# A change to a kernel

A Trainium2 kernel in raw Bass for eight cores. Each change is traced through the code before it is run; then its result is given, and at the end why.

## The inputs

From the reference program:

~~~python
kernel_name = 'mk_seq_postln_d1_jaxref_1024_b21275'
def setup_inputs(seed: int = 0):
    np.random.seed(seed)
    _w = jnp.asarray
    def _L0_attn_setup():
        import jax, jax.numpy as jnp
        import numpy as np
        B, S, D, K = (4, 4096, 1024, 64)
        key = jax.random.key(seed)
        kx, kq, kk, kv, ko = jax.random.split(key, 5)
        scale = 1.0 / np.sqrt(D)
        return {'x': jax.random.normal(kx, (B, S, D), dtype=jnp.float32), 'Wq': jax.random.uniform(kq, (K, D), dtype=jnp.float32, minval=-scale, maxval=scale), 'Wk': jax.random.uniform(kk, (K, D), dtype=jnp.float32, minval=-scale, maxval=scale), 'Wv': jax.random.uniform(kv, (K, D), dtype=jnp.float32, minval=-scale, maxval=scale), 'Wo': jax.random.uniform(ko, (D, K), dtype=jnp.float32, minval=-1.0 / np.sqrt(K), maxval=1.0 / np.sqrt(K))}
    _L0_attn_in = _L0_attn_setup()
    def _L0_ffn_setup():
        import jax, jax.numpy as jnp
        import numpy as np
        B, S, H, E, K, F = (4, 2048, 1024, 8, 512, 4096)
        key = jax.random.key(seed)
        k0, k1, k2, k3 = jax.random.split(key, 4)
        sc = lambda d: 1.0 / np.sqrt(d).astype(np.float32)
        return {'x': jax.random.normal(k0, (B, S, H), jnp.float32), 'Wg': jax.random.normal(k1, (E, H), jnp.float32) * sc(H), 'W1': jax.random.normal(k2, (E, H, F), jnp.float32) * sc(H), 'b1': jnp.zeros((E, F), jnp.float32), 'W2': jax.random.normal(k3, (E, F, H), jnp.float32) * sc(F), 'b2': jnp.zeros((E, H), jnp.float32)}
    _L0_ffn_in = _L0_ffn_setup()
    _d = {
        "L0_attn_x": _L0_attn_in["x"],
        "L0_attn_Wq": _L0_attn_in["Wq"],
        "L0_attn_Wk": _L0_attn_in["Wk"],
        "L0_attn_Wv": _L0_attn_in["Wv"],
        "L0_attn_Wo": _L0_attn_in["Wo"],
        "L0_ffn_Wg": _L0_ffn_in["Wg"],
        "L0_ffn_W1": _L0_ffn_in["W1"],
        "L0_ffn_b1": _L0_ffn_in["b1"],
        "L0_ffn_W2": _L0_ffn_in["W2"],
        "L0_ffn_b2": _L0_ffn_in["b2"],
    }
    _x0 = _d["L0_attn_x"]
    _d["L0_attn_x"] = jax.random.normal(jax.random.fold_in(jax.random.key(seed), 1), (8, 2048, 1024), dtype=_x0.dtype)
    del _x0
    return _d
~~~

## The kernel

This version passes the check below. Parts that the changes do not touch are left out, as marked.

~~~python
import numpy as np
import ml_dtypes
import concourse.bass as bass
import concourse.mybir as mybir
from concourse.bass_utils import run_bass_kernel_spmd
from contextlib import ExitStack
F32 = mybir.dt.float32
BF16 = mybir.dt.bfloat16
I32 = mybir.dt.int32
AF = mybir.ActivationFunctionType
ALU = mybir.AluOpType
IOA = bass.IndirectOffsetOnAxis
AX = mybir.AxisListType.X
S = 2048
D = 1024
HT = 8
E = 8
F = 4096
FT = 32
QD = 64
KSEL = 512
NCH = S // 128
NG = 4
NS = KSEL // 128
EPS = 1e-5
# ... lines 26 to 31 left out
AM_OFF = [0, 512, 896, 1152]
# ... lines 33 to 42 left out
def build_program():
    nc = bass.Bass("TRN2", target_bir_lowering=False)
    def din(name, shape, dt=F32):
        return nc.dram_tensor(name, shape, dt, kind="ExternalInput").ap()
    x_d = din("x", [S, D])
    xT_d = din("xT", [NG, 128, HT * 512])
    wkvq_d = din("wkvq", [128, HT * 192])
    woN_d = din("woN", [128, HT * QD])
    woT_d = din("woT", [QD, D])
    wg_d = din("wg", [128, HT * 32])
    w1_d = din("w1", [E, 8, 128, 4096])
    w2_d = din("w2", [E, 2, 4, 128, 4096])
# ... lines 55 to 61 stand in the diff
    x1bf = nc.dram_tensor("x1bf", [S, D], BF16, kind="Internal").ap()
    with ExitStack() as st_:
        def sb(name, shape, dt=F32):
            return st_.enter_context(nc.sbuf_tensor(name, shape, dt))
        def sem(name):
            return st_.enter_context(nc.semaphore(name))
        big0 = sb("big0", [128, FT * 512], BF16)
        ring = sb("ring", [128, RING, 4096], BF16)
        exT2 = [sb(f"exT{i}", [128, HT * KSEL], BF16) for i in range(2)]
# ... lines 71 to 75 left out
        slot = [ring[:, i, :].rearrange("p (j f) -> p j f", j=HT) for i in range(RING)]
        xTf = [big0[:, 8192 * i:8192 * (i + 1)].bitcast(F32).rearrange(
            "p (k t) -> p k t", k=HT) for i in range(2)]
        xTb = [exT2[i][:].rearrange("p (k t) -> p k t", k=HT) for i in range(2)]
        def two_slots(i):
            return ring[:, i:i + 2, :].rearrange("p s f -> p (s f)").bitcast(F32)
        xn = [outsb[:]] + [two_slots(i).rearrange("p (c d) -> p c d", d=D)
# ... lines 83 to 85 left out
        xsel = [t.bitcast(F32).rearrange("p (c d) -> p c d", d=D)
                for t in (exg[:].rearrange("p s d -> p (s d)"), exT2[0][:])]
        pre_f = two_slots(6)
# ... lines 89 to 95 stand in the diff
        Qb = [pre_b[0:QD, 2048 + 512 * i:2560 + 512 * i] for i in range(2)]
        woT_b = pre_b[0:QD, 3072:4096]
        pick_f = pick_a[:].rearrange("p c t -> p (c t)").bitcast(F32)
        exp_k = pick_f[0:QD, 0:512]
        exp_q = pick_f[0:QD, 512:1024]
        pre_g = two_slots(4)
        num_f = pre_g[0:QD + 1, 0:512]
        wg_f = pre_g[:, 512:768].rearrange("p (k e) -> p k e", k=HT)
        wg_c = pre_g[:, 768:1024].rearrange("p (k e) -> p k e", k=HT)
        mean_w = pre_g[:, 1024:1152]
        pre_h = pre_g[:, 1152:2560].bitcast(BF16)
        amb = pre_h[:, 0:1280]
        num_b = pre_h[0:QD, 1280:1792]
        kvt = pre_h[:, 1792:2312].rearrange("p (c m) -> p c m", c=4)
        sq_scr = sb("sq_scr", [128, D], BF16)
        state_f = sb("state_f", [QD, QD + 1])
        kv_b = sb("kv_b", [QD, QD + 1], BF16)
        wg_s = sb("wg_s", [128, 32])
        wg_m = sb("wg_m", [128, 32])
        gw_e = sb("gw_e", [QD + 1, 9])
# ... lines 116 to 119 left out
        rden = sb("rden", [128, NCH])
# ... lines 121 to 127 left out
        sums = sb("sums", [128, NCH, 2])
        ssq = sb("ssq", [128, NCH])
        mean1 = sb("mean1", [128, NCH])
        msq1 = sb("msq1", [128, NCH])
        var1 = sb("var1", [128, NCH])
        ln1 = sb("ln1", [128, NCH])
        rstd1 = sb("rstd1", [128, NCH])
# ... lines 135 to 155 left out
        gsum = sb("gsum", [128, NS])
        G2 = [sb(f"G{i}", [128, NS]) for i in range(2)]
        idx2 = [sb(f"idx{i}", [128, NS], I32) for i in range(2)]
# ... lines 159 to 165 stand in the diff
        same = cb[:, 640:768]
# ... lines 167 to 176 stand in the diff
        rstd2 = sb("rstd2", [128, NCH])
        shift2 = sb("shift2", [128, NCH])
        fin = e_sb[:].rearrange("p c e -> p (c e)")
        fin_st = fin[:, 0:48].rearrange("p (s v) -> p s v", s=NS)
        fin_mv = fin[:, 48:56].rearrange("p (s v) -> p s v", s=NS)
        fin_ln = fin[:, 56:60]
        fin_rstd = fin[:, 60:64]
        fin_shift = fin[:, 64:68]
# ... lines 185 to 200 stand in the diff
        s_woTb = sem("s_woTb")
        s_wgs = sem("s_wgs")
        s_wgm = sem("s_wgm")
        s_wgc = sem("s_wgc")
# ... lines 205 to 210 stand in the diff
        s_exp = sem("s_exp")
        s_vb = sem("s_vb")
        s_part = sem("s_part")
        s_feat = sem("s_feat")
        s_kvt = sem("s_kvt")
        s_kvts = sem("s_kvts")
        s_am = sem("s_am")
        s_amb = sem("s_amb")
        s_num = sem("s_num")
        s_numf = sem("s_numf")
        s_numb = sem("s_numb")
        s_st = sem("s_st")
        s_kvs = sem("s_kvs")
        s_gd = sem("s_gd")
        s_lgx = sem("s_lgx")
        s_del = sem("s_del")
        s_x1p = sem("s_x1p")
        s_sq = sem("s_sq")
        s_var = sem("s_var")
        s_ln = sem("s_ln")
        s_rstd = sem("s_rstd")
# ... lines 232 to 274 left out
        def _(sync):
            def load_xT(g):
                if g >= 2:
                    sync.wait_ge(s_gx, g - 1)
                sync.dma_start(out=xTf[g % 2].rearrange("p k t -> p (k t)"),
                               in_=xT_d[g]).then_inc(s_xT[g], 16)
            def load_xn(g):
                sync.dma_start(
# ... lines 283 to 291 stand in the diff
            load_xT(3)
            load_xn(2)
            load_xn(3)
            for g in range(NG):
                sync.wait_ge(s_norm, 4 * (g + 1))
                sync.dma_start(
                    out=x1acc[512 * g:512 * (g + 1), :].rearrange("(c p) d -> p c d", p=128),
                    in_=xn[g]).then_inc(s_x1st, 16)
# ... lines 300 to 311 left out
        def _(gpsimd):
            def wload(gi):
                e, k = divmod(gi, NPC)
                if gi >= RING:
                    gpsimd.wait_ge(s_tffn, piece_done(gi - RING))
                src = w1_d[e, k] if k < 8 else w2_d[e, (k - 8) // 4, (k - 8) % 4]
                gpsimd.dma_start(out=ring[:, gi % RING, :],
                                 in_=src).then_inc(s_wld[gi % RING], 16)
# ... lines 320 to 333 left out
            def scatter_adds(e):
# ... lines 335 to 337 left out
                for sN in range(NS):
                    gpsimd.indirect_dma_start(
                        x1acc, IOA(idx2[e % 2][:, sN:sN + 1], 0),
                        outsb[:, sN, :], None,
                        compute_op=ALU.add,
                    ).then_inc(s_gsc, 16)
            gpsimd.wait_ge(s_woT, 16)
# ... lines 345 to 351 stand in the diff
                                         rstd1[:, c:c + 1], nmr1[:, c:c + 1],
                                         ALU.mult, ALU.add).then_inc(s_norm, 1)
                gpsimd.wait_ge(s_norm, 4 * (g + 1))
# ... lines 355 to 365 stand in the diff
            wload(7)
            gpsimd.wait_ge(s_x1st, 16 * NG)
            for gi in range(8, RING):
                wload(gi)
            for gi in range(RING, E * NPC):
                e, k = divmod(gi - RING, NPC)
                wload(gi)
# ... lines 373 to 391 left out
                    outsb[:, sN, :], None,
                ).then_inc(s_fout, 16)
# ... lines 394 to 470 stand in the diff
                                       amb[:, AM_OFF[j]:AM_OFF[j] + n],
# ... lines 472 to 500 stand in the diff
            for r in range(ROUNDS):
                tensor.wait_ge(s_cnt, r + 1)
# ... lines 503 to 509 left out
            tensor.transpose(bank[2][:, 0:128], slot_t, identf).then_inc(s_slotT, 1)
            def t_dispatch(e):
                tensor.wait_ge(s_pick, e + 1)
                for c in range(NCH):
                    mm = tensor.matmul(ps_gd, pick_a[:, c, :],
                                       pay[:, c, :, :].rearrange("p s v -> p (s v)"),
                                       start=(c == 0), stop=(c == NCH - 1))
                mm.then_inc(s_disp, 1)
            def t_exT(e, sN):
# ... lines 519 to 525 left out
                mm.then_inc(s_ext, 1)
# ... lines 527 to 529 left out
            for e in range(E):
# ... lines 531 to 533 left out
                for g8 in range(8):
# ... lines 535 to 538 left out
                    for jj in range(4):
# ... lines 540 to 549 left out
                        mm.then_inc(s_tffn, 1)
# ... lines 551 to 553 left out
                for hh in range(2):
                    for q in range(4):
# ... lines 556 to 559 left out
                        for i in range(NS):
# ... lines 561 to 565 left out
                            for f in range(8):
                                mm = tensor.matmul(PS4[sN][:],
# ... lines 568 to 570 left out
                            if q == 3:
                                mm = tensor.matmul(PS4[sN][:], ones_b[:],
                                                   b2bf2[e % 2][0:1, 512 * hh:512 * (hh + 1)],
                                                   start=False, stop=True)
                                mm.then_inc(s_tffn, 1)
                        if q < 3:
                            mm.then_inc(s_tffn, 1)
# ... lines 578 to 580 left out
        def _(vector):
            vcnt = [0]
            def vg(ins):
# ... lines 584 to 598 stand in the diff
                vector.scalar_tensor_tensor(Qb[g % 2], exp_q, 1.0, bank[1][0:QD, :],
                                            ALU.min, ALU.max).then_inc(s_feat, 1)
            def stats_a(g):
                cs = slice(4 * g, 4 * g + 4)
                vg(vector.tensor_tensor(mean1[:, cs], sums[:, cs, 0], sums[:, cs, 1], ALU.add))
                vg(vector.tensor_scalar_mul(mean1[:, cs], mean1[:, cs], 1.0 / D))
                vg(vector.tensor_tensor(msq1[:, cs], mean1[:, cs], mean1[:, cs], ALU.mult))
                vector.wait_ge(s_sq, 4 * g + 4)
                vector.scalar_tensor_tensor(var1[:, cs], ssq[:, cs], 1.0 / D, msq1[:, cs],
                                            ALU.mult, ALU.subtract).then_inc(s_var, 1)
            def stats_b(g):
                cs = slice(4 * g, 4 * g + 4)
                vector.wait_ge(s_rstd, g + 1)
                vector.scalar_tensor_tensor(nmr1[:, cs], mean1[:, cs], -1.0, rstd1[:, cs],
                                            ALU.mult, ALU.mult).then_inc(s_nmr, 1)
                vg(vector.tensor_tensor(
                    lg[:, cs, :], lgx[:, cs, :],
                    rstd1[:, cs].unsqueeze(2).broadcast_to((128, 4, E)), ALU.mult))
                vg(vector.reduce_max(lmax[:, cs].unsqueeze(2), lg[:, cs, :], AX))
                vector.tensor_tensor(
                    lg[:, cs, :], lg[:, cs, :],
                    lmax[:, cs].unsqueeze(2).broadcast_to((128, 4, E)),
                    ALU.subtract).then_inc(s_lgm, 1)
            def stats_c(g):
                cs = slice(4 * g, 4 * g + 4)
                vector.wait_ge(s_esm, g + 1)
                vg(vector.reduce_sum(esum[:, cs].unsqueeze(2), e_sb[:, cs, :], AX))
                vg(vector.reciprocal(erec[:, cs], esum[:, cs]))
                vector.tensor_tensor(
                    sm_sb[:, cs, :], e_sb[:, cs, :],
                    erec[:, cs].unsqueeze(2).broadcast_to((128, 4, E)),
                    ALU.mult).then_inc(s_sm, 1)
            vector.memset(one_row[:], 1.0)
            vector.memset(ones_b[:], 1.0)
            vector.memset(kbias[:, 0:QD], 1.0)
            vector.memset(kbias[:, QD:128], 0.0)
            vector.memset(kvt[:, :, 128:129], 1.0)
            vector.memset(mean_w, 1.0 / D)
            vg(vector.memset(gw_e[:], 0.0))
            vector.memset(gw_e[QD:QD + 1, 8:9], 1.0)
# ... lines 639 to 679 stand in the diff
                vg(vector.tensor_tensor(
                    gdr[:, cs, :], gd_ps[:, :, 0:E],
# ... lines 682 to 711 stand in the diff
                vg(vector.tensor_tensor(cand[:], thr[:].bitcast(I32).broadcast_to((128, 8)),
                                        step_s[:, r, :], ALU.bitwise_or))
                with nc.allow_low_precision(reason="counts up to 128 are exact in bf16"):
                    for k in range(1, 8):
                        ins = vector.tensor_scalar(ge[:, k - 1, :], prob,
                                                   cand[:, k:k + 1].bitcast(F32), None,
                                                   ALU.is_ge, ALU.add,
                                                   accum_out=cnt[:, k:k + 1])
                ins.then_inc(s_cnt, 1)
                vector.wait_ge(s_sum, r + 1)
                vg(vector.scalar_tensor_tensor(kept[:], bank[3][:, 0:8], float(KSEL),
                                               cand[:].bitcast(F32),
                                               ALU.is_ge, ALU.mult))
                vg(vector.reduce_max(thr[:], kept[:], AX))
            with nc.allow_low_precision(reason="counts up to 128 are exact in bf16"):
                vector.tensor_scalar(gt, prob, thr[:], None, ALU.is_gt, ALU.add,
                                     accum_out=tot[:, 0:1])
                vector.tensor_scalar(eq, prob, thr[:], None, ALU.is_equal, ALU.add,
                                     accum_out=tot[:, 1:2]).then_inc(s_tot, 1)
# ... lines 731 to 742 left out
            vector.scalar_tensor_tensor(slot_t, gt, 4096.0, eq,
                                        ALU.add, ALU.add).then_inc(s_slot, 1)
# ... lines 745 to 755 left out
            def picks(e):
# ... lines 757 to 773 left out
                vector.tensor_tensor(
# ... lines 775 to 777 left out
                    ALU.mult).then_inc(s_pick, 1)
            def slots_of(e):
# ... lines 780 to 783 left out
                vector.scalar_tensor_tensor(idx2[e % 2][:], dg[:, :, 1], 128.0,
                                            dg[:, :, 0], ALU.mult,
                                            ALU.add).then_inc(s_idx, 1)
# ... lines 787 to 790 left out
            for e in range(E - 1):
                picks(e + 1)
                slots_of(e + 1)
                for hh in range(2):
                    for i in range(NS):
# ... lines 796 to 799 left out
                        vector.tensor_scalar(outsb[:, sN, 512 * hh:512 * (hh + 1)],
                                             PS4[sN][:], G2[e % 2][:, sN:sN + 1],
                                             None, ALU.mult).then_inc(s_vffn, 1)
# ... lines 803 to 807 left out
            def shift_of(c):
                vector.wait_ge(s_rstd2, c + 1)
                vector.scalar_tensor_tensor(shift2[:, c:c + 1], mv[:, c, 0:1], -1.0,
                                            rstd2[:, c:c + 1], ALU.mult,
                                            ALU.mult).then_inc(s_shift2, 1)
            def last_half(hh, i):
# ... lines 814 to 817 left out
                vector.scalar_tensor_tensor(outsb[:, sN, hs], PS4[sN][:],
                                            G2[e % 2][:, sN:sN + 1],
                                            xsel[sN // 2][:, sN % 2, hs],
                                            ALU.mult, ALU.add).then_inc(s_vffn, 1)
# ... lines 822 to 840 left out
            for i in range(NS):
# ... lines 842 to 845 left out
                vector.scalar_tensor_tensor(fin_shift[:, sN:sN + 1], fin_mv[:, sN, 0:1], -1.0,
                                            fin_rstd[:, sN:sN + 1], ALU.mult,
# ... lines 848 to 874 stand in the diff
            def parts(g):
# ... lines 876 to 918 stand in the diff
                    scalar.wait_ge(s_ext, NS * e + sN + 1)
                    scalar.activation(
                        exT2[e % 2][:].rearrange("p (k s) -> p k s", k=HT)[
                            :, :, 128 * sN:128 * (sN + 1)],
# ... lines 923 to 929 stand in the diff
                    scalar.activation(h1T(kk), bank[kk % 2][:], AF.Gelu_apprx_tanh,
                                      bias=b1f[:, e, kk:kk + 1]).then_inc(s_affn, 1)
                if e + 1 < E:
                    a_exT(e + 1)
            def rstd_of(c):
                scalar.wait_ge(s_var2, c + 1)
                scalar.activation(lnv[:, c:c + 1], mv[:, c, 1:2], AF.Ln,
                                  bias=C_EPS).then_inc(s_ln2, 1)
                scalar.wait_ge(s_ln2, c + 1)
                scalar.activation(rstd2[:, c:c + 1], lnv[:, c:c + 1], AF.Exp,
                                  scale=-0.5).then_inc(s_rstd2, 1)
            rstd_of(0)
            for c in range(NCH):
# ... lines 943 to 945 left out
                scalar.activation(x2[:, c, :], x2[:, c, :], AF.Identity,
                                  bias=shift2[:, c:c + 1],
                                  scale=rstd2[:, c:c + 1]).then_inc(s_norm2, 1)
            def fin_rstd_of(i):
                sN = S_ORDER[1][i]
                scalar.wait_ge(s_fvar, i + 1)
                scalar.activation(fin_ln[:, sN:sN + 1], fin_mv[:, sN, 1:2], AF.Ln,
                                  bias=C_EPS).then_inc(s_fln, 1)
                scalar.wait_ge(s_fln, i + 1)
                scalar.activation(fin_rstd[:, sN:sN + 1], fin_ln[:, sN:sN + 1], AF.Exp,
                                  scale=-0.5).then_inc(s_frstd, 1)
            for i in range(NS):
# ... lines 958 to 960 left out
                scalar.activation(outsb[:, sN, :], outsb[:, sN, :], AF.Identity,
                                  bias=fin_shift[:, sN:sN + 1],
                                  scale=fin_rstd[:, sN:sN + 1]).then_inc(s_fnorm, 1)
    return nc
def _consts():
    i = np.arange(128)
    bf = ml_dtypes.bfloat16
    triu = (i[:, None] <= i[None, :]).astype(np.float32)
    cmask = np.concatenate([triu, np.ones((128, 384), np.float32)], axis=1)
    same = i[:, None] % E == i[None, :] % E
    before = same & (i[:, None] // E < i[None, :] // E)
    t = i[:, None] + 128 * np.arange(NCH)[None, :]
# ... lines 973 to 981 stand in the diff
def _rows_by_tile(w):
    n, m = w.shape
    return np.ascontiguousarray(
        w.reshape(n // 128, 128, m).transpose(1, 0, 2)).reshape(128, -1)
def _w1_tiles(w1):
    w = np.asarray(w1).reshape(E, 8, 128, 8, 512)
    return np.ascontiguousarray(w.transpose(0, 3, 2, 1, 4)).reshape(E, 8, 128, 4096)
def _w2_tiles(w2):
    w = np.asarray(w2).reshape(E, 4, 8, 128, 2, 512)
    return np.ascontiguousarray(w.transpose(0, 4, 1, 3, 2, 5)).reshape(E, 2, 4, 128, 4096)
def kernel(L0_attn_x, L0_attn_Wq, L0_attn_Wk, L0_attn_Wv, L0_attn_Wo,
           L0_ffn_Wg, L0_ffn_W1, L0_ffn_b1, L0_ffn_W2, L0_ffn_b2):
    x = np.asarray(L0_attn_x)
# ... lines 995 to 1018 left out
~~~

## The check

Each version is built for the chip and then run in the instruction-level simulator with its race detector on. The run must end, and the outputs must be finite and agree with the reference within bounds. A version can fail by a data race, a semaphore race, a deadlock, NaN or inf, wrong values, a read of memory that it has not written, or a refusal by the build. The simulator fills memory that was never written with NaN and refuses most reads of bytes that still belong to an earlier tile. The race detector takes semaphore waits and drains, with what follows from them, as order. Queue order serves between TensorE's matmuls and transposes, except in the row-tile case below; on another engine it does not order a compute instruction's write after an earlier compute instruction's read, whatever the distance. It also counts as data races, when nothing orders them, two engines on one PSUM bank and 32-partition quadrant, reads included; two matmuls from different row tiles of one tiling mode into one bank and quadrant; and two Pool instructions in which different Q7 cores both read or both write the same 16 partitions, the cores being counted from each operand's start partition. A wait on an engine's compute instruction covers its earlier compute instructions. Most reads of SBUF or PSUM bytes last written under another tensor's name are refused, padding included.

## Change 1, to the kernel above

~~~diff
--- before.py
+++ after.py
@@ -55,7 +55,7 @@
     b1_d = din("b1", [128, E * FT])
     b2_d = din("b2", [E, D])
     cb_d = din("cb", [128, 1060], BF16)
-    cf_d = din("cf", [128, 138])
+    cf_d = din("cf", [128, 128])
     step_d = din("step", [128, ROUNDS * 8], I32)
     out_d = nc.dram_tensor("out", [S, D], F32, kind="ExternalOutput").ap()
     x1acc = nc.dram_tensor("x1acc", [S, D], F32, kind="Internal").ap()
@@ -89,7 +89,7 @@
         wkvq_f = pre_f[:, 0:1536]
         woT_f = pre_f[0:QD, 1536:2560]
         woN_f = pre_f[:, 2560:3072].rearrange("p (k m) -> p k m", k=HT)
-        part = [pre_f[:, 3072 + 512 * i:3584 + 512 * i] for i in range(2)]
+        part = [pre_f[:, 3072 + 128 * i:3200 + 128 * i] for i in range(2)]
         pre_b = exg[:].rearrange("p s d -> p (s d)")
         wkvq_b = pre_b[:, 0:1536].rearrange("p (k m) -> p k m", k=HT)
         KVb = pre_b[:, 1536:2048]
@@ -159,7 +159,8 @@
         b1f = sb("b1f", [128, E, FT])
         b2bf2 = [sb(f"b2bf{i}", [1, D], BF16) for i in range(2)]
         cb = sb("cb_s", [128, 1060], BF16)
-        cf = sb("cf_s", [128, 138])
+        cf = sb("cf_s", [128, 128])
+        cns = sb("cns", [128, 2])
         step_s = sb("step_s", [128, ROUNDS, 8], I32)
         identb = cb[:, 0:128]
         cmask = cb[:, 128:640]
@@ -167,10 +168,9 @@
         before = cb[:, 768:896]
         ids_sb = cb[:, 896:928].rearrange("p (c t) -> p c t", t=2)
         iota_s = cb[:, 928:1060]
-        identf = cf[:, 0:128]
-        sel32 = cf[:, 128:136]
-        C_EPS = cf[:, 136:137]
-        C_NEG = cf[0:QD, 137:138]
+        identf = cf[:]
+        C_EPS = cns[:, 0:1]
+        C_NEG = cns[0:QD, 1:2]
         half_st = sb("half_st", [128, NCH, 12])
         mv = sb("mv", [128, NCH, 2])
         lnv = sb("lnv", [128, NCH])
@@ -185,16 +185,26 @@
         bank = [st_.enter_context(nc.psum_tensor(f"bank{i}", [128, 512], F32))
                 for i in range(8)]
         kvt_ps = bank[7][:, 0:256].bitcast(BF16)
-        gd_ps = bank[7][:, 256:292].rearrange("p (c e) -> p c e", e=9)
-        xg_ps = bank[7][:, 320:352].rearrange("p (c e) -> p c e", e=E)
+        am_ps = [bank[3][:, 0:512], bank[4][:, 0:384], bank[2][:, 128:384], bank[4][:, 384:512]]
+        gx_ps = bank[2][:, 0:128]
+        st_ps = bank[7][0:QD, 256:256 + QD + 1]
+        xt_ps = bank[1][:, 0:128]
+        xg_ps = xt_ps.rearrange("p (c m) -> p c m", m=32)[:, :, 0:E]
+        gd_ps = bank[1][:, 128:164].rearrange("p (c e) -> p c e", e=9)
+        gw_ps = bank[6][0:QD, 0:8]
+        wm_ps = bank[6][:, 32:64]
         ps_gd = bank[4][:, 0:5 * NS]
         ps_ex = [bank[5][:].bitcast(BF16), bank[6][:].bitcast(BF16)]
         PS4 = [bank[2], bank[3], bank[0], bank[1]]
         s_wkvq = sem("s_wkvq")
         s_xT = [sem(f"s_xT{g}") for g in range(NG)]
+        s_xTh = sem("s_xTh")
+        s_wg = sem("s_wg")
+        s_woN = sem("s_woN")
+        s_step = sem("s_step")
+        s_b1 = sem("s_b1")
         s_xn = [sem(f"s_xn{g}") for g in range(NG)]
         s_cst = sem("s_cst")
-        s_wsm = sem("s_wsm")
         s_woT = sem("s_woT")
         s_init = sem("s_init")
         s_wb = sem("s_wb")
@@ -205,6 +215,7 @@
         s_gw = sem("s_gw")
         s_gwe = sem("s_gwe")
         s_xTb = sem("s_xTb")
+        s_xTc = sem("s_xTc")
         s_kv = sem("s_kv")
         s_q = sem("s_q")
         s_gx = sem("s_gx")
@@ -283,9 +294,19 @@
                     out=xn[g],
                     in_=x_d[512 * g:512 * (g + 1), :].rearrange("(c p) d -> p c d", p=128),
                 ).then_inc(s_xn[g], 16)
+            sync.dma_start(out=wg_f.rearrange("p k e -> p (k e)"),
+                           in_=wg_d).then_inc(s_wg, 16)
             sync.dma_start(out=wkvq_f, in_=wkvq_d).then_inc(s_wkvq, 16)
-            load_xT(0)
+            for h, s_half in ((0, s_xT[0]), (1, s_xTh)):
+                sync.dma_start(
+                    out=xTf[0][:, 4 * h:4 * h + 4, :].rearrange("p k t -> p (k t)"),
+                    in_=xT_d[0, :, 2048 * h:2048 * (h + 1)]).then_inc(s_half, 16)
+            sync.dma_start(out=cb[:], in_=cb_d).then_inc(s_cst, 16)
+            sync.dma_start(out=woN_f.rearrange("p k m -> p (k m)"),
+                           in_=woN_d).then_inc(s_woN, 16)
             load_xT(1)
+            sync.dma_start(out=woT_f, in_=woT_d).then_inc(s_woT, 16)
+            sync.dma_start(out=cf[:], in_=cf_d).then_inc(s_cst, 16)
             load_xn(0)
             load_xT(2)
             load_xn(1)
@@ -345,7 +366,14 @@
             gpsimd.tensor_copy(woT_b, woT_f).then_inc(s_woTb, 1)
             b2load(0)
             b2load(1)
-            for g in range(NG):
+            def cast_hi(g):
+                gpsimd.wait_ge(s_xT[g], 16)
+                gpsimd.wait_ge(s_xTc, g)
+                if g >= 2:
+                    gpsimd.wait_ge(s_q, g - 1)
+                gpsimd.tensor_copy(xTb[g % 2][:, 4:8, :],
+                                   xTf[g % 2][:, 4:8, :]).then_inc(s_xTc, 1)
+            def norm(g):
                 gpsimd.wait_ge(s_nmr, g + 1)
                 for c in range(4 * g, 4 * g + 4):
                     gpsimd.tensor_scalar(xn[g][:, c % 4, :], xn[g][:, c % 4, :],
@@ -355,11 +383,20 @@
                 gpsimd.dma_start(
                     out=x1bf[512 * g:512 * (g + 1), :].rearrange("(c p) d -> p c d", p=128),
                     in_=xn[g]).then_inc(s_x1b, 16)
-                if g == 1:
-                    gpsimd.wait_ge(s_xn[3], 16)
-                if g >= 1:
-                    wload(2 * g - 2)
-                    wload(2 * g - 1)
+            cast_hi(1)
+            cast_hi(2)
+            norm(0)
+            cast_hi(3)
+            norm(1)
+            gpsimd.wait_ge(s_xn[3], 16)
+            wload(0)
+            wload(1)
+            norm(2)
+            wload(2)
+            wload(3)
+            norm(3)
+            wload(4)
+            wload(5)
             gpsimd.wait_ge(s_x1b, 16 * NG)
             gathers(0)
             wload(6)
@@ -394,77 +431,69 @@
             gpsimd.wait_ge(s_fout, 16 * NS)
         @block.tensor
         def _(tensor):
-            def t_kvq(g):
-                xb = xTb[g % 2]
-                tensor.wait_ge(s_xTb, g + 1)
-                if g > 0:
-                    tensor.wait_ge(s_feat, 2 * g - 1)
-                    tensor.wait_ge(s_vb, g)
+            def mm_kv(g, lo, hi):
+                for kt in range(lo, hi):
+                    mm = tensor.matmul(bank[0][:], wkvq_b[:, kt, 0:128], xTb[g % 2][:, kt, :],
+                                       start=False, stop=(kt == HT - 1))
+                return mm
+            def mm_q(g, lo, hi):
+                for kt in range(lo, hi):
+                    mm = tensor.matmul(bank[1][0:QD, :], wkvq_b[:, kt, 128:192],
+                                       xTb[g % 2][:, kt, :],
+                                       start=False, stop=(kt == HT - 1))
+                return mm
+            def bias_kv():
                 tensor.matmul(bank[0][:], kbias[:], one_row[:], start=True, stop=False)
-                for kt in range(HT):
-                    mm = tensor.matmul(bank[0][:], wkvq_b[:, kt, 0:128], xb[:, kt, :],
-                                       start=False, stop=(kt == HT - 1))
-                mm.then_inc(s_kv, 1)
-                if g > 0:
-                    tensor.wait_ge(s_feat, 2 * g)
+            def bias_q():
                 tensor.matmul(bank[1][0:QD, :], ones_b[0:1, 0:QD], one_row[:],
                               start=True, stop=False)
-                for kt in range(HT):
-                    mm = tensor.matmul(bank[1][0:QD, :], wkvq_b[:, kt, 128:192], xb[:, kt, :],
-                                       start=False, stop=(kt == HT - 1))
-                mm.then_inc(s_q, 1)
+            def t_kv(g):
+                tensor.wait_ge(s_feat, 2 * g - 1)
+                tensor.wait_ge(s_vb, g)
+                if g >= 2:
+                    tensor.wait_ge(s_x1p, 4 * (g - 2) + 1)
+                bias_kv()
+                tensor.wait_ge(s_xTb, g + 1)
+                mm_kv(g, 0, 4)
+                tensor.wait_ge(s_xTc, g + 1)
+                mm_kv(g, 4, HT).then_inc(s_kv, 1)
+            def t_q(g):
+                tensor.wait_ge(s_feat, 2 * g)
+                bias_q()
+                mm_q(g, 0, HT).then_inc(s_q, 1)
             def t_gate(g):
                 if g > 0:
                     tensor.wait_ge(s_part, g)
+                    tensor.wait_ge(s_amb, 4 * g)
                 for kt in range(HT):
-                    r = 32 * (kt % 4)
-                    mm = tensor.matmul(bank[2][r:r + 32, :], wg_c[:, kt, :],
-                                       xTf[g % 2][:, kt, :],
-                                       start=(kt < 4), stop=(kt >= 4))
+                    for c in range(4):
+                        mm = tensor.matmul(gx_ps[32 * c:32 * (c + 1), :], wg_c[:, kt, :],
+                                           xTf[g % 2][:, kt, 128 * c:128 * (c + 1)],
+                                           start=(kt == 0), stop=(kt == HT - 1))
                 mm.then_inc(s_gx, 1)
-            tensor.wait_ge(s_init, 1)
-            tensor.wait_ge(s_wb, 1)
-            t_kvq(0)
-            tensor.wait_ge(s_wgs, 1)
-            tensor.matmul(bank[7][:, 0:32], mean_w, wg_s[:],
-                          start=True, stop=True).then_inc(s_wgm, 1)
-            tensor.wait_ge(s_wgc, 1)
-            for kt in range(HT):
-                mm = tensor.matmul(bank[7][0:QD, 64:72], woN_f[:, kt, :], wg_c[:, kt, 0:E],
-                                   start=(kt == 0), stop=(kt == HT - 1))
-            mm.then_inc(s_gw, 1)
-            t_gate(0)
-            for g in range(NG):
+            def t_am(g):
                 tensor.wait_ge(s_feat, 2 * g + 2)
                 tensor.wait_ge(s_vb, g + 1)
+                tensor.wait_ge(s_part, g + 1)
                 if g > 0:
-                    tensor.wait_ge(s_lgx, g)
-                else:
-                    tensor.wait_ge(s_gwe, 1)
-                    tensor.wait_ge(s_cst, 48)
+                    tensor.wait_ge(s_kvs, g)
                 for c in range(4):
                     mm = tensor.transpose(kvt_ps[:, 128 * c:128 * (c + 1)],
                                           KVb[:, 128 * c:128 * (c + 1)], identb)
                 mm.then_inc(s_kvt, 1)
-                if g > 0:
-                    tensor.wait_ge(s_x1p, 4 * g - 1)
                 for j in range(4):
-                    n = 128 * (4 - j)
-                    if j >= 2:
-                        tensor.wait_ge(s_amb, 4 * g + j - 1)
-                    tensor.matmul(bank[3 + j % 2][:, 0:n], KVb[0:QD, 128 * j:128 * (j + 1)],
-                                  Qb[g % 2][:, 128 * j:512],
-                                  start=True, stop=True).then_inc(s_am, 1)
-                if g + 1 < NG:
-                    t_kvq(g + 1)
-                    t_gate(g + 1)
+                    mm = tensor.matmul(am_ps[j], KVb[0:QD, 128 * j:128 * (j + 1)],
+                                       Qb[g % 2][:, 128 * j:512],
+                                       start=True, stop=True)
+                mm.then_inc(s_am, 1)
+            def t_num(g):
                 if g > 0:
                     tensor.wait_ge(s_x1p, 4 * g)
                     tensor.wait_ge(s_kvs, g)
                     tensor.matmul(bank[5][0:QD + 1, :], kv_b[:], Qb[g % 2],
                                   start=True, stop=False)
                 tensor.wait_ge(s_kvts, g + 1)
-                tensor.wait_ge(s_amb, 4 * g + 4)
+                tensor.wait_ge(s_amb, 4 * (g + 1))
                 for j in range(4):
                     n = 128 * (4 - j)
                     mm = tensor.matmul(bank[5][0:QD + 1, 128 * j:512], kvt[:, j, 64:129],
@@ -472,29 +501,72 @@
                                        start=(g == 0 and j == 0), stop=(j == 3))
                 mm.then_inc(s_num, 1)
                 for c in range(4):
-                    mm = tensor.matmul(bank[7][0:QD, 0:QD + 1], kvt[:, c, 0:QD],
+                    mm = tensor.matmul(st_ps, kvt[:, c, 0:QD],
                                        kvt[:, c, 64:129], start=(c == 0), stop=(c == 3))
                 mm.then_inc(s_st, 1)
-                tensor.wait_ge(s_kvs, g + 1)
+            def t_gd(g):
+                if g + 1 < NG:
+                    tensor.wait_ge(s_feat, 2 * g + 4)
+                tensor.wait_ge(s_part, g + 1)
+                tensor.transpose(xt_ps, part[g % 2], identf)
                 tensor.wait_ge(s_numf, g + 1)
-                tensor.wait_ge(s_part, g + 1)
                 for c in range(4):
-                    tensor.matmul(gd_ps[:, c, :], num_f[:, 128 * c:128 * (c + 1)], gw_e[:],
-                                  start=True, stop=True)
-                    mm = tensor.matmul(xg_ps[:, c, :], part[g % 2][:, 128 * c:128 * (c + 1)],
-                                       sel32, start=True, stop=True)
+                    mm = tensor.matmul(gd_ps[:, c, :], num_f[:, 128 * c:128 * (c + 1)], gw_e[:],
+                                       start=True, stop=True)
                 mm.then_inc(s_gd, 1)
+            def t_delta(g, c, b):
+                tensor.matmul(bank[b][:], num_b[:, 128 * c:128 * (c + 1)],
+                              woT_b[:, 0:512], start=True, stop=True)
+                tensor.matmul(bank[b + 1][:], num_b[:, 128 * c:128 * (c + 1)],
+                              woT_b[:, 512:1024], start=True, stop=True).then_inc(s_del, 1)
+            tensor.wait_ge(s_init, 1)
+            tensor.wait_ge(s_wgs, 1)
+            tensor.matmul(wm_ps, mean_w, wg_s[:], start=True, stop=True).then_inc(s_wgm, 1)
+            tensor.wait_ge(s_wb, 1)
+            bias_kv()
+            bias_q()
+            tensor.wait_ge(s_xTb, 1)
+            mm_kv(0, 0, 4)
+            mm_q(0, 0, 4)
+            tensor.wait_ge(s_xTc, 1)
+            mm_kv(0, 4, HT).then_inc(s_kv, 1)
+            mm_q(0, 4, HT).then_inc(s_q, 1)
+            tensor.wait_ge(s_wgc, 1)
+            t_gate(0)
+            tensor.wait_ge(s_woN, 16)
+            for kt in range(HT):
+                mm = tensor.matmul(gw_ps, woN_f[:, kt, :], wg_c[:, kt, 0:E],
+                                   start=(kt == 0), stop=(kt == HT - 1))
+            mm.then_inc(s_gw, 1)
+            tensor.wait_ge(s_cst, 32)
+            t_am(0)
+            t_kv(1)
+            t_q(1)
+            t_gate(1)
+            tensor.wait_ge(s_gwe, 1)
+            tensor.wait_ge(s_woTb, 1)
+            for g in range(NG):
+                t_num(g)
+                t_gd(g)
+                if g + 1 < NG:
+                    t_am(g + 1)
                 tensor.wait_ge(s_numb, g + 1)
-                if g == 0:
-                    tensor.wait_ge(s_woTb, 1)
-                for c in range(4):
-                    if c >= 2:
-                        tensor.wait_ge(s_x1p, 4 * g + c - 1)
-                    b = 3 if c % 2 == 0 else 5
-                    tensor.matmul(bank[b][:], num_b[:, 128 * c:128 * (c + 1)],
-                                  woT_b[:, 0:512], start=True, stop=True)
-                    tensor.matmul(bank[b + 1][:], num_b[:, 128 * c:128 * (c + 1)],
-                                  woT_b[:, 512:1024], start=True, stop=True).then_inc(s_del, 1)
+                tensor.wait_ge(s_lgx, g + 1)
+                t_delta(g, 0, 0)
+                t_delta(g, 1, 5)
+                if g + 2 < NG:
+                    t_kv(g + 2)
+                    tensor.wait_ge(s_x1p, 4 * g + 2)
+                    t_delta(g, 2, 5)
+                    t_q(g + 2)
+                    tensor.wait_ge(s_x1p, 4 * g + 3)
+                    t_delta(g, 3, 5)
+                    t_gate(g + 2)
+                else:
+                    tensor.wait_ge(s_x1p, 4 * g + 1)
+                    t_delta(g, 2, 0)
+                    tensor.wait_ge(s_x1p, 4 * g + 2)
+                    t_delta(g, 3, 5)
             tensor.wait_ge(s_sm, NG)
             tensor.transpose(bank[2][:, 0:128], sm_sb[:].rearrange("p c e -> p (c e)"),
                              identf).then_inc(s_probT, 1)
@@ -584,15 +656,16 @@
                 ins.then_inc(s_vself, 1)
                 vcnt[0] += 1
                 vector.wait_ge(s_vself, vcnt[0])
-            def cast_xT(g):
+            def cast_lo(g):
                 vector.wait_ge(s_xT[g], 16)
                 if g >= 2:
                     vector.wait_ge(s_q, g - 1)
-                vector.tensor_copy(xTb[g % 2], xTf[g % 2]).then_inc(s_xTb, 1)
+                vector.tensor_copy(xTb[g % 2][:, 0:4, :],
+                                   xTf[g % 2][:, 0:4, :]).then_inc(s_xTb, 1)
             def feats(g):
                 vector.wait_ge(s_exp, 2 * g + 1)
                 if g > 0:
-                    vector.wait_ge(s_am, 4 * g)
+                    vector.wait_ge(s_am, g)
                 vector.scalar_tensor_tensor(KVb[0:QD, :], exp_k, 1.0, bank[0][0:QD, :],
                                             ALU.min, ALU.max).then_inc(s_feat, 1)
                 vector.wait_ge(s_exp, 2 * g + 2)
@@ -639,41 +712,60 @@
             vector.memset(cnt[:, 0:1], float(KSEL // NCH))
             vector.memset(thr[:], 0.0)
             vector.memset(zero[:], 0.0)
+            vector.memset(cns[:, 0:1], EPS)
+            vector.memset(cns[:, 1:2], -1.0)
             vector.memset(state_f[:], 0.0).then_inc(s_init, 1)
-            vector.wait_ge(s_wkvq, 16)
-            vector.tensor_copy(wkvq_b.rearrange("p k m -> p (k m)"), wkvq_f).then_inc(s_wb, 1)
-            cast_xT(0)
-            vector.wait_ge(s_wsm, 48)
+            def masks(g):
+                vector.wait_ge(s_am, g + 1)
+                for j in range(4):
+                    n = 128 * (4 - j)
+                    vector.tensor_tensor(amb[:, AM_OFF[j]:AM_OFF[j] + n],
+                                         am_ps[j], cmask[:, 0:n],
+                                         ALU.mult).then_inc(s_amb, 1)
+            def x_plus_attn(g, c, b):
+                cc = 4 * g + c
+                vector.wait_ge(s_del, cc + 1)
+                vector.scalar_tensor_tensor(
+                    xn[g][:, c, 0:512], bank[b][:], rden[:, cc:cc + 1],
+                    xn[g][:, c, 0:512], ALU.mult, ALU.add,
+                    accum_out=sums[:, cc, 0:1])
+                vector.scalar_tensor_tensor(
+                    xn[g][:, c, 512:1024], bank[b + 1][:], rden[:, cc:cc + 1],
+                    xn[g][:, c, 512:1024], ALU.mult, ALU.add,
+                    accum_out=sums[:, cc, 1:2]).then_inc(s_x1p, 1)
+            vector.wait_ge(s_wg, 16)
             vector.reduce_sum(wg_s[:].unsqueeze(2), wg_f.rearrange("p k e -> p e k"),
                               AX).then_inc(s_wgs, 1)
             vector.wait_ge(s_wgm, 1)
-            vg(vector.tensor_copy(wg_m[:], bank[7][:, 0:32]))
+            vg(vector.tensor_copy(wg_m[:], wm_ps))
             vector.tensor_tensor(wg_c, wg_f,
                                  wg_m[:].unsqueeze(1).broadcast_to((128, HT, 32)),
                                  ALU.subtract).then_inc(s_wgc, 1)
+            vector.wait_ge(s_wkvq, 16)
+            vector.tensor_copy(wkvq_b.rearrange("p k m -> p (k m)"), wkvq_f).then_inc(s_wb, 1)
+            cast_lo(0)
+            vector.wait_ge(s_xTh, 16)
+            vector.tensor_copy(xTb[0][:, 4:8, :], xTf[0][:, 4:8, :]).then_inc(s_xTc, 1)
             feats(0)
             vector.wait_ge(s_gw, 1)
-            vector.tensor_copy(gw_e[0:QD, 0:E], bank[7][0:QD, 64:72]).then_inc(s_gwe, 1)
-            cast_xT(1)
-            vector.wait_ge(s_cst, 48)
+            vector.tensor_copy(gw_e[0:QD, 0:E], gw_ps).then_inc(s_gwe, 1)
+            vector.wait_ge(s_cst, 32)
+            cast_lo(1)
+            masks(0)
             for g in range(NG):
                 cs = slice(4 * g, 4 * g + 4)
-                for j in range(4):
-                    n = 128 * (4 - j)
-                    vector.wait_ge(s_am, 4 * g + j + 1)
-                    vector.tensor_tensor(amb[:, AM_OFF[j]:AM_OFF[j] + n],
-                                         bank[3 + j % 2][:, 0:n], cmask[:, 0:n],
-                                         ALU.mult).then_inc(s_amb, 1)
-                if g > 0:
-                    stats_b(g - 1)
                 if g + 1 < NG:
                     feats(g + 1)
+                if g > 0:
+                    vector.wait_ge(s_x1p, 4 * g)
+                    stats_a(g - 1)
                 vector.wait_ge(s_numf, g + 1)
                 vector.tensor_copy(num_b, num_f[0:QD, :]).then_inc(s_numb, 1)
                 vector.wait_ge(s_st, g + 1)
-                vg(vector.tensor_tensor(state_f[:], state_f[:], bank[7][0:QD, 0:QD + 1],
-                                        ALU.add))
+                vg(vector.tensor_tensor(state_f[:], state_f[:], st_ps, ALU.add))
                 vector.tensor_copy(kv_b[:], state_f[:]).then_inc(s_kvs, 1)
+                if g > 0:
+                    stats_b(g - 1)
                 vector.wait_ge(s_gd, g + 1)
                 vg(vector.tensor_scalar_add(deneps[:, cs].unsqueeze(2), gd_ps[:, :, 8:9], 1e-6))
                 vg(vector.reciprocal(rden[:, cs], deneps[:, cs]))
@@ -682,30 +774,26 @@
                     rden[:, cs].unsqueeze(2).broadcast_to((128, 4, E)), ALU.mult))
                 vector.tensor_tensor(lgx[:, cs, :], gdr[:, cs, :], xg_ps,
                                      ALU.add).then_inc(s_lgx, 1)
+                if g + 2 < NG:
+                    cast_lo(g + 2)
                 vector.wait_ge(s_xn[g], 16)
-                for c in range(4):
-                    cc = 4 * g + c
-                    b = 3 if c % 2 == 0 else 5
-                    vector.wait_ge(s_del, cc + 1)
-                    vector.scalar_tensor_tensor(
-                        xn[g][:, c, 0:512], bank[b][:], rden[:, cc:cc + 1],
-                        xn[g][:, c, 0:512], ALU.mult, ALU.add,
-                        accum_out=sums[:, cc, 0:1])
-                    vector.scalar_tensor_tensor(
-                        xn[g][:, c, 512:1024], bank[b + 1][:], rden[:, cc:cc + 1],
-                        xn[g][:, c, 512:1024], ALU.mult, ALU.add,
-                        accum_out=sums[:, cc, 1:2]).then_inc(s_x1p, 1)
-                if g + 2 < NG:
-                    cast_xT(g + 2)
-                if g > 0:
-                    stats_c(g - 1)
-                vector.wait_ge(s_x1p, 4 * g + 4)
-                stats_a(g)
+                x_plus_attn(g, 0, 0)
+                x_plus_attn(g, 1, 5)
+                if g + 1 < NG:
+                    masks(g + 1)
+                x_plus_attn(g, 2, 5 if g + 2 < NG else 0)
+                x_plus_attn(g, 3, 5)
+                if g > 1:
+                    stats_c(g - 2)
+            stats_c(NG - 2)
+            vector.wait_ge(s_x1p, 4 * NG)
+            stats_a(NG - 1)
             stats_b(NG - 1)
             stats_c(NG - 1)
             vector.wait_ge(s_sm, NG)
             vg(vector.tensor_copy(gsplit[:, :, :, 0], sm_sb[:]))
             vg(vector.tensor_tensor(gres, sm_sb[:], gsplit[:, :, :, 0], ALU.subtract))
+            vector.wait_ge(s_step, 16)
             vector.wait_ge(s_probT, 1)
             vg(vector.tensor_copy(prob, bank[2][:, 0:128]))
             for r in range(ROUNDS):
@@ -848,27 +936,21 @@
                                             ALU.mult).then_inc(s_fshift, 1)
         @block.scalar
         def _(scalar):
-            scalar.dma_start(out=wg_f.rearrange("p k e -> p (k e)"),
-                             in_=wg_d).then_inc(s_wsm, 16)
-            scalar.dma_start(out=cf[:], in_=cf_d).then_inc(s_cst, 16)
-            scalar.dma_start(out=woN_f.rearrange("p k m -> p (k m)"),
-                             in_=woN_d).then_inc(s_wsm, 16)
-            scalar.dma_start(out=cb[:], in_=cb_d).then_inc(s_cst, 16)
-            scalar.dma_start(out=woT_f, in_=woT_d).then_inc(s_woT, 16)
             scalar.dma_start(out=step_s[:].rearrange("p r k -> p (r k)"),
-                             in_=step_d).then_inc(s_cst, 16)
+                             in_=step_d).then_inc(s_step, 16)
             scalar.dma_start(out=b1f[:].rearrange("p e f -> p (e f)"),
-                             in_=b1_d).then_inc(s_wsm, 16)
-            def exps(g):
+                             in_=b1_d).then_inc(s_b1, 16)
+            def exp_kv(g):
                 scalar.wait_ge(s_kv, g + 1)
                 if g > 0:
                     scalar.wait_ge(s_feat, 2 * g)
                 scalar.activation(exp_k, bank[0][0:QD, :], AF.Exp,
                                   bias=C_NEG).then_inc(s_exp, 1)
                 if g > 0:
-                    scalar.wait_ge(s_am, 4 * g)
+                    scalar.wait_ge(s_am, g)
                 scalar.activation(KVb[QD:128, :], bank[0][QD:128, :],
                                   AF.Copy).then_inc(s_vb, 1)
+            def exp_of_q(g):
                 scalar.wait_ge(s_q, g + 1)
                 scalar.activation(exp_q, bank[1][0:QD, :], AF.Exp,
                                   bias=C_NEG).then_inc(s_exp, 1)
@@ -876,43 +958,62 @@
                 scalar.wait_ge(s_gx, g + 1)
                 if g >= 2:
                     scalar.wait_ge(s_gd, g - 1)
-                scalar.activation(part[g % 2], bank[2][:], AF.Copy).then_inc(s_part, 1)
+                scalar.activation(part[g % 2], gx_ps, AF.Copy).then_inc(s_part, 1)
+            def squares(g, c):
+                cc = 4 * g + c
+                scalar.wait_ge(s_x1p, cc + 1)
+                if cc > 0:
+                    scalar.wait_ge(s_sq, cc)
+                scalar.activation(sq_scr[:], xn[g][:, c, :], AF.Square,
+                                  accum_out=ssq[:, cc:cc + 1]).then_inc(s_sq, 1)
+            def rstd_of_x1(g):
+                cs = slice(4 * g, 4 * g + 4)
+                scalar.wait_ge(s_var, g + 1)
+                scalar.activation(ln1[:, cs], var1[:, cs], AF.Ln,
+                                  bias=C_EPS).then_inc(s_ln, 1)
+                scalar.wait_ge(s_ln, g + 1)
+                scalar.activation(rstd1[:, cs], ln1[:, cs], AF.Exp,
+                                  scale=-0.5).then_inc(s_rstd, 1)
             def e_soft(g):
                 cs = slice(4 * g, 4 * g + 4)
                 scalar.wait_ge(s_lgm, g + 1)
                 scalar.activation(e_sb[:, cs, :], lg[:, cs, :], AF.Exp).then_inc(s_esm, 1)
-            scalar.wait_ge(s_cst, 48)
-            exps(0)
+            scalar.wait_ge(s_init, 1)
+            exp_kv(0)
+            exp_of_q(0)
             parts(0)
             for g in range(NG):
-                cs = slice(4 * g, 4 * g + 4)
                 scalar.wait_ge(s_kvt, g + 1)
                 if g > 0:
                     scalar.wait_ge(s_st, g)
                 scalar.activation(kvt[:, :, 0:128],
                                   kvt_ps.rearrange("p (c m) -> p c m", c=4),
                                   AF.Copy).then_inc(s_kvts, 1)
-                if g + 1 < NG:
-                    exps(g + 1)
+                if g == 0:
+                    exp_kv(1)
+                    exp_of_q(1)
+                    parts(1)
+                else:
+                    squares(g - 1, 0)
+                    squares(g - 1, 1)
+                    if g + 1 < NG:
+                        exp_kv(g + 1)
+                    squares(g - 1, 2)
+                    if g + 1 < NG:
+                        exp_of_q(g + 1)
+                    squares(g - 1, 3)
+                    if g + 1 < NG:
+                        parts(g + 1)
                 scalar.wait_ge(s_num, g + 1)
                 scalar.activation(num_f, bank[5][0:QD + 1, :], AF.Copy).then_inc(s_numf, 1)
-                if g + 1 < NG:
-                    parts(g + 1)
                 if g > 0:
-                    e_soft(g - 1)
-                for c in range(4):
-                    cc = 4 * g + c
-                    scalar.wait_ge(s_x1p, cc + 1)
-                    if cc > 0:
-                        scalar.wait_ge(s_sq, cc)
-                    scalar.activation(sq_scr[:], xn[g][:, c, :], AF.Square,
-                                      accum_out=ssq[:, cc:cc + 1]).then_inc(s_sq, 1)
-                scalar.wait_ge(s_var, g + 1)
-                scalar.activation(ln1[:, cs], var1[:, cs], AF.Ln,
-                                  bias=C_EPS).then_inc(s_ln, 1)
-                scalar.wait_ge(s_ln, g + 1)
-                scalar.activation(rstd1[:, cs], ln1[:, cs], AF.Exp,
-                                  scale=-0.5).then_inc(s_rstd, 1)
+                    rstd_of_x1(g - 1)
+                if g > 1:
+                    e_soft(g - 2)
+            e_soft(NG - 2)
+            for c in range(4):
+                squares(NG - 1, c)
+            rstd_of_x1(NG - 1)
             e_soft(NG - 1)
             def a_exT(e):
                 for sN in range(NS):
@@ -923,7 +1024,7 @@
                         ps_ex[sN % 2].rearrange("p (k s) -> p k s", k=HT),
                         AF.Copy).then_inc(s_exe, 1)
             a_exT(0)
-            scalar.wait_ge(s_wsm, 48)
+            scalar.wait_ge(s_b1, 16)
             for e in range(E):
                 for kk in range(FT):
                     scalar.wait_ge(s_tffn, e * T_FFN + kk + 1)
@@ -973,9 +1074,7 @@
     ids = np.stack([t % 128, t // 128], axis=-1).reshape(128, NCH * 2)
     iota = np.tile(np.concatenate([i, np.arange(NS)])[None, :], (128, 1))
     cb = np.concatenate([np.eye(128), cmask, same, before, ids, iota], axis=1).astype(bf)
-    sel32 = (i[:, None] % 32 == np.arange(E)[None, :]).astype(np.float32)
-    cf = np.concatenate([np.eye(128), sel32, np.full((128, 1), EPS), np.full((128, 1), -1.0)],
-                        axis=1).astype(np.float32)
+    cf = np.eye(128).astype(np.float32)
     step = np.arange(8)[None, :] << (27 - 3 * np.arange(ROUNDS))[:, None]
     step = np.tile(step.reshape(1, 8 * ROUNDS), (128, 1)).astype(np.int32)
     return dict(cb=cb, cf=cf, step=step)
~~~

### Trace

1. Hunks in order.
 - `cf` shrinks to [128,128]; `part` becomes two [128,128] blocks in `pre_f`; new `cns` [128,2] holds EPS and -1; `sel32` goes.
 - PSUM map: `am_ps` in banks 3, 4, 2, 4; `gx_ps` bank 2; `xt_ps`/`gd_ps` bank 1; `gw_ps`/`wm_ps` bank 6; `st_ps` bank 7.
 - Semaphores `s_xTh`, `s_wg`, `s_woN`, `s_step`, `s_b1`, `s_xTc` come; `s_wsm` goes.
 - Sync takes most weight loads; `xT[0]` arrives in halves.
 - GpSimd gets `cast_hi` and an unrolled norm/wload order.
 - TensorE is rebuilt: gate transposed, `t_am` all at once, deltas in banks 0/1 or 5/6.
 - VectorE gets `cast_lo`, `masks`, `x_plus_attn`, with stats delayed a group.
 - ScalarE is reordered, with `squares` interleaved; `_consts` follows `cf`.

2. Values of the gate. `gx_ps[32*c:32*(c+1), :]` receives 32 rows of `wg_c` against tokens 128c..128c+127, kt 0..7, start at kt 0. All 128 rows are written, so `part` is full. `transpose(xt_ps, part, identf)` gives [token, 32c+e], and the view `(c m)` with m=32, 0:E selects it. The old sum by `sel32` is no longer needed, since each quadrant already sums all eight kt. Four start matmuls share bank 2; per the Trainium skill's PSUM page a start clears bits only in its own bank × quadrants, so c=1 does not disturb c=0. K is 128, so there is one row tile.

3. Does a start in a shared bank lose data? `am_ps[3]` starts in bank 4 beside `am_ps[1]`, and four `gd_ps` starts follow `xt_ps` in bank 1. That page says bits are cleared, not data, and none of these groups accumulates later. Group 0 opens banks 0 and 1 together, two different banks. Harmless.

4. New constants. `vector.memset(cns...)` precedes `state_f` memset with `s_init`; ScalarE begins with `wait_ge(s_init, 1)`, which covers earlier VectorE instructions. `cb`, `cf` give `s_cst` 32; TensorE and VectorE wait 32 before `identb`, `identf`, `cmask`. `step_s` is behind `s_step` 16, `b1f` behind `s_b1` 16, `woN_f` behind `s_woN`, `wg_f` behind `s_wg`. Printed lines hold no leftover `s_wsm` or 48.

5. `xTb`/`xTf`. Half 0 is covered by `s_xT[0]`, half 1 by `s_xTh`. VectorE casts both for g=0, giving `s_xTb` 1, `s_xTc` 1. `cast_hi(1)` waits `s_xTc` 1, so can two engines' increments swap? No: GpSimd cannot add the second until VectorE's first has landed. `cast_hi(2)` waits `s_q` 1, the last reader of `xTb[0]`; `cast_hi(3)` waits `s_q` 2. `load_xT(2)` waits `s_gx` 1; `t_gate(0)` lies behind TensorE's waits on `s_xTb` 1 and `s_xTc` 1, so both casts have read `xTf[0]`. g=3 is alike with `s_gx` 2.

6. Banks 0 and 1. `t_kv(1)` waits `s_feat` 1, `s_vb` 1; `t_q(1)` `s_feat` 2. `t_gd(0)` writes bank 1 after `s_feat` 4, which itself follows `s_exp` 4. `t_delta(0,0,0)` writes banks 0, 1: `t_am(1)` waited `s_vb` 2 and `s_feat` 4, and `s_lgx` 1 closes the reads of `gd_ps` and `xg_ps`. `t_kv(2)` waits `s_x1p` 1, closing both halves of delta 0, and `t_q(2)` follows it. At g=2 the second use of banks 0/1 waits `s_x1p` 9; at g=3 `t_num` waits `s_x1p` 12 before `t_gd(3)`. VectorE and ScalarE meet in bank 0 only in different quadrants (0:64 against 64:128).

7. Banks 2, 3, 4. `t_am(g)` waits `s_part` g+1, so ScalarE has left bank 2. `t_gate(g)` waits `s_part` g and `s_amb` 4g, so masks have left it. `t_am(1)` needs masks(0) finished: `t_num(0)` waited `s_amb` 4 earlier on TensorE. `masks` waits `s_am` g+1, on the last of four matmuls.

8. Banks 5, 6, 7. `num` in bank 5 is read by ScalarE, and `s_numf` is waited in `t_gd` before delta 1. Deltas 2 and 3 wait `s_x1p` 4g+2 and 4g+3 when both use bank 5; at g≥2 delta 3 waits 4g+2, which covers delta 1, and delta 2 is in banks 0/1. Bank 6: `gw` follows `s_wgc`, the loop follows `s_gwe`. Bank 7: `t_am(g)` waits `s_kvs` g, after the read of `st_ps`; `st` writes after `s_kvts`.

9. SBUF reuse. `amb` rewritten by masks(1) after `x_plus_attn(0,1)`: `s_del` 2 follows `t_num(0)` on TensorE, whose matmuls complete in program order. `num_f` at g=1 follows `s_num` 2, behind `t_gd(0)` and the wait on `s_numb` 1. `num_b` at g=1 follows `x_plus_attn(0,3)`. `KVb` waits `s_am` g on both writers. `part[0]` at g=2 waits `s_gd` 1, after the transpose of g=0. `lgx` read a group later is covered by VectorE's wait on `s_x1p` 4g. `kvt` waits `s_st` g. `Qb[0]` at g=2 comes after `t_num(0)` by the same `s_del` chain.

10. Can the new order lock? GpSimd places `norm(0)` before `cast_hi(3)`, and `t_kv(3)` needs `s_xTc` 4. `norm(0)` needs `s_nmr` 1: VectorE g=1, `stats_b(0)`, before its `s_gd` 2 wait. That needs `s_rstd` 1, ScalarE g=1 after `s_num` 2; ScalarE needs `s_kv` 3, `s_q` 3, `s_gx` 3, all issued in TensorE g=0, and `t_num(1)` opens TensorE g=1. `s_var` 1 comes from `stats_a(0)` before VectorE waits `s_numf` 2. The chain ends before `t_kv(3)`.

11. Other loops. TensorE g=0: `t_gate(2)` wants `s_amb` 8; VectorE runs masks(1) after delta 1, before delta 2, and `s_am` 2 precedes. `t_am(1)` wants `s_kvs` 1, given before VectorE waits `s_gd`. `stats_c(0)` at g=2 wants `s_esm` 1: ScalarE g=2, after `rstd_of_x1(1)`, whose `s_var` 2 comes at the top of VectorE g=2. At g=3 `stats_c(1)` meets `e_soft(1)` likewise; after the loops `stats_c(2)` meets `e_soft(2)`, and the `s_sm` count still reaches 4. Sync's `load_xT(3)` waits `s_gx` 2 from `t_gate(1)`, before the loop.

12. Ring slots. `wload(4)`, `wload(5)` overwrite `pre_g` after `norm(3)`, whose `s_nmr` 4 follows `s_x1p` 16 and all TensorE deltas. `wload(6)` follows `s_x1b`. Lines 300–311 and 320–333 are not printed, so nothing rests on them. SBUF growth is about zero: `cf` loses 40 bytes a partition and `cns` adds 8.

13. Weighing: no open access and no cycle was found. The riskiest new access is `t_delta(g,0,0)` into banks 0 and 1, just read by both VectorE and ScalarE; `s_vb` g+2 and `s_feat` 2g+4 in `t_am(g+1)`, with `s_lgx` g+1, close it. The forecast is a pass.

Verdict before the run: it passes the check (chance of passing: 84 in 100).

### Result

The version passed the check. It also gave the right result on a Trainium2 chip.

## Why change 1 passed

A near version failed with a data race:

~~~text
PsumBankConflict: PSUM bank conflict (core 0): Activation READ(bank2) and the earlier PE WRITE(bank2) both use PSUM bank 2, partitions 0-31, and nothing orders them: the earlier instruction is PE instruction #59 and engine Activation is only synchronized with PE instructions through #51.
Prior Instruction I-670 :  PE Matmult out=[dt.float32@bank2_set+420:[[512, 64], [1, 8]]] in=[dt.float32@ring_set+9184:[[28672, 128], [1, 8]], dt.float32@ring_set+15296:[[28672, 128], [1, 64]]] start_tensor_calc=False stop_tensor_calc=True tile_size=(128, 64) tile_position=(0, 0)  update:S[s_gw]++1
[cut]
~~~

From that version to this one (the hunks that bear on the fault; 9 others are left out):

~~~diff
--- before.py
+++ after.py
@@ -186,12 +186,12 @@
                 for i in range(8)]
         kvt_ps = bank[7][:, 0:256].bitcast(BF16)
-        am_ps = [bank[3][:, 0:512], bank[4][:, 0:384], bank[7][:, 256:512], bank[4][:, 384:512]]
+        am_ps = [bank[3][:, 0:512], bank[4][:, 0:384], bank[2][:, 128:384], bank[4][:, 384:512]]
         gx_ps = bank[2][:, 0:128]
-        st_ps = bank[2][0:QD, 128:128 + QD + 1]
-        xt_ps = bank[2][:, 256:384]
+        st_ps = bank[7][0:QD, 256:256 + QD + 1]
+        xt_ps = bank[1][:, 0:128]
         xg_ps = xt_ps.rearrange("p (c m) -> p c m", m=32)[:, :, 0:E]
-        gd_ps = bank[2][:, 384:420].rearrange("p (c e) -> p c e", e=9)
-        gw_ps = bank[2][0:QD, 420:428]
-        wm_ps = bank[2][:, 428:460]
+        gd_ps = bank[1][:, 128:164].rearrange("p (c e) -> p c e", e=9)
+        gw_ps = bank[6][0:QD, 0:8]
+        wm_ps = bank[6][:, 32:64]
         ps_gd = bank[4][:, 0:5 * NS]
         ps_ex = [bank[5][:].bitcast(BF16), bank[6][:].bitcast(BF16)]
@@ -465,4 +465,5 @@
                 if g > 0:
                     tensor.wait_ge(s_part, g)
+                    tensor.wait_ge(s_amb, 4 * g)
                 for kt in range(HT):
                     for c in range(4):
@@ -474,4 +475,7 @@
                 tensor.wait_ge(s_feat, 2 * g + 2)
                 tensor.wait_ge(s_vb, g + 1)
+                tensor.wait_ge(s_part, g + 1)
+                if g > 0:
+                    tensor.wait_ge(s_kvs, g)
                 for c in range(4):
                     mm = tensor.transpose(kvt_ps[:, 128 * c:128 * (c + 1)],
~~~

Bank 2 could break most easily. `t_gate(0)` fills `gx_ps` there, and ScalarE's `parts(0)` reads it after only `s_gx` 1.

In the near version `gw_ps` was `bank[2][0:QD, 420:428]`. Its eight matmuls follow the gate and end with `s_gw`, which ScalarE never awaits. The message names that write: `bank2_set+420`, 64 partitions by 8, updating `s_gw`. Activation is synchronized with PE only through #51 and the last gw matmul is #59, so the eight not covered, #52 to #59, are gw's. Counted in the printed order, #51 is the gate's last matmul, which carries `s_gx`, and the printed ScalarE code reads bank 2 only through `gx_ps`, so the reader is `parts(0)`; the message cuts its operand.

Here `gw_ps` is in bank 6, so the matmuls between `t_gate(0)` and `t_am(0)` leave bank 2 alone. The next TensorE write to bank 2 is `am_ps[2]` in `t_am(0)`, held by the added `tensor.wait_ge(s_part, g + 1)`. The reverse direction, a gate overwriting a bank that `masks` still reads, is held by `tensor.wait_ge(s_amb, 4 * g)`.

The deciding rule is in the message and the Trainium skill's PSUM page: two engines on one bank and 32-partition quadrant need an order, even at disjoint columns. That page measured such overlaps on trn2 as `PSUM_COLLISION` with wrong reads. The near version on a chip: not run.

The trace in hindsight. The forecast was right. Steps 7 and 8 decided it together: step 8 has gw in bank 6, and step 7 has `s_part` g+1 and `s_amb` 4g for the writes that remain on bank 2.

Step 6 is too wide, true only of accesses without an order between them, in "VectorE and ScalarE meet in bank 0 only in different quadrants": `exp_k` and `feats` both read `bank[0][0:QD]`, ordered by `s_exp` and `s_feat`.

Step 13 is false for g=3 in "`s_feat` 2g+4 in `t_am(g+1)`": no `t_am(4)` exists. There `t_num(3)`'s `s_x1p` 12 and `s_lgx` 4 serve.

The trace named no fault. The pass settles the lock doubts of steps 10 and 11 for the simulator. Step 12 left lines 300–311 and 320–333 unjudged.

To carry over. When small PSUM results are packed into a bank that another engine drains, check that the drain's semaphore comes after every TensorE write to that bank and quadrant, or that the next such write waits for the drain.
